# A change to a kernel

A Trainium2 kernel in raw Bass. Each change is traced through the code before it is run; then its result is given, and at the end why.

## The inputs

From the reference program:

~~~python
kernel_name = 'mk_cond_resid_d4_seqx_r2_8cd747'
~~~

The reference program's inputs, by name, type and shape:

~~~text
x: float32 [8, 512, 512]
cond_1024: float32 [8, 512]
mask_Bx1x1xS_ff0: float32 [8, 1, 1, 512]
L0_cond_w_W: float32 [1024, 1024]
L0_cond_w_b: float32 [1024]
L0_cond_wx_W: float32 [512, 512]
L0_cond_wx_b: float32 [512]
L0_cond_wh_W: float32 [512, 512]
L0_cond_wh_b: float32 [512]
L1_cond_Wx: float32 [512, 512]
L1_cond_Wh: float32 [512, 512]
L1_cond_b: float32 [512]
L2_cond_Wx: float32 [512, 512]
L2_cond_Wh: float32 [512, 512]
L2_cond_b: float32 [512]
L3_cond_c_attn_w: float32 [512, 1536]
L3_cond_c_attn_b: float32 [1536]
L3_cond_c_proj_w: float32 [512, 512]
L3_cond_c_proj_b: float32 [512]
L3_cond_uk_w: float32 [512, 512]
L3_cond_uk_b: float32 [512]
L3_cond_uv_w: float32 [512, 512]
L3_cond_uv_b: float32 [512]
~~~

## The kernel

This version passes the check below. Parts that the changes do not touch are left out, as marked.

~~~python
from contextlib import ExitStack
import concourse.bass as bass
from concourse import mybir
F32 = mybir.dt.float32
ALU = mybir.AluOpType
ACT = mybir.ActivationFunctionType
AX = mybir.AxisListType
P = 128
B, T, D = 8, 512, 512
KC = D // P
CH = 16
NCH = T // CH
N = CH * B
ROUNDS = NCH + 4
G0 = 3 * KC
XW = G0 + KC
SLOTS = 2
BIAS_ROWS = [("w_b", 8), ("wh_b", 4), ("wx_b", 4), ("b1", 4), ("b2", 4),
             ("qkv_b", 12), ("proj_b", 4), ("uk_b", 4), ("uv_b", 4)]
BIAS_AT = {}
_at = 0
for _name, _n in BIAS_ROWS:
    BIAS_AT[_name] = _at
    _at += _n
NBIAS = _at
def fills_of(m):
    out = []
    if -1 <= m < NCH - 1:
        out += [(0, g) for g in range(G0)]
    if 0 <= m - 1 < NCH:
        out += [(1, g) for g in range(KC)]
    if 0 <= m - 3 < NCH:
        out += [(2, g) for g in range(KC)]
    return out
def plan(m):
    fills = fills_of(m)
    n = len(fills)
    by_step = [fills[n * s // CH:n * (s + 1) // CH] for s in range(CH)]
    chunk_ops = [[] for _ in range(CH)]
    if m < NCH - 1:
        chunk_ops[0].append(("stage", 0, m + 1))
    at = 1
    for layer, c in ((1, m - 1), (2, m - 3)):
        if 0 <= c < NCH:
            chunk_ops[at].append(("add", layer - 1, c))
            chunk_ops[at + 1].append(("stage", layer, c))
        at += 2
    if 0 <= m - 5 < NCH:
        chunk_ops[at].append(("add", 2, m - 5))
    layers = [l for l, c in ((0, m - 2), (1, m - 4)) if 0 <= c < NCH]
    return {"scan0": 0 <= m < NCH, "scan12": layers, "fills": by_step, "chunk_ops": chunk_ops}
class Mem:
    pass
def clear_signals(nc, mem):
    nc.all_engine_barrier(sems_to_clear=mem.sem_range)
def scan_rounds(nc, mem, sems, first, times):
    plans = [plan(first), plan(first + 1)]
    steps = [(u, t) for u in range(2) for t in range(CH)]
    S = len(steps)
    if times > 1:
        with nc.Fori(0, times) as i:
            scan_block(nc, mem, sems, plans, steps, S, first, i)
            clear_signals(nc, mem)
    else:
        scan_block(nc, mem, sems, plans, steps, S, first, None)
        clear_signals(nc, mem)
def scan_block(nc, mem, sems, plans, steps, S, first, i):
    s = sems
    X, stage, h0, h12, xw0, xw12 = mem.X, mem.stage, mem.h0, mem.h12, mem.xw0, mem.xw12
    def counts(per_step):
        out = [0]
        for u, t in steps:
            out.append(out[-1] + per_step(u, t))
        return out
    n0 = counts(lambda u, t: int(plans[u]["scan0"]))
    n12 = counts(lambda u, t: int(bool(plans[u]["scan12"])))
    nfill = counts(lambda u, t: len(plans[u]["fills"][t]))
    nchunk = counts(lambda u, t: len(plans[u]["chunk_ops"][t]))
    staged = {}
    q = 0
    for u, t in steps:
        for kind, layer, c in plans[u]["chunk_ops"][t]:
            q += 1
            if kind == "stage":
                staged[u, layer] = q
    last_fill = {}
    q = 0
    for u, t in steps:
        for layer, g in plans[u]["fills"][t]:
            q += 1
            last_fill[u, layer] = q
    half = nfill[CH]
    def before(u, t):
        return (u, t - 1) if t else (1 - u, CH - 1)
    with nc.Block(no_gpsimd_drain=True) as block:
        @block.tensor
        def _(pe):
            def main0(n, u, t):
                if n0[n]:
                    pe.wait_ge(s.h0_new, n0[n])
                us, ts = before(u, t)
                for k in range(KC):
                    for j in range(KC):
                        mm = pe.matmul(mem.ps0[32 * j:32 * j + B, 0:G0 // KC * P],
                                       h0[:, us, k, ts, :], mem.wh0[:, k, j, :],
                                       start=(k == 0), stop=(k == KC - 1))
                mm.then_inc(s.main0_done, 1)
            def main12(n, u, t, ks):
                if n12[n] and ks[0] == 0:
                    pe.wait_ge(s.h12_new, n12[n])
                us, ts = before(u, t)
                for k in ks:
                    for l in plans[u]["scan12"]:
                        for j in range(2):
                            at = 32 * (2 * l + j)
                            mm = pe.matmul(mem.ps12[at:at + B, 0:2 * P],
                                           h12[:, us, l, k, ts, :],
                                           mem.wh12[:, l, k, 2 * P * j:2 * P * (j + 1)],
                                           start=(k == 0), stop=(k == KC - 1))
                if ks[-1] == KC - 1:
                    mm.then_inc(s.main12_done, 1)
            fill = 0
            for n, (u, t) in enumerate(steps):
                p = plans[u]
                if p["scan0"]:
                    main0(n, u, t)
                if p["scan12"]:
                    main12(n, u, t, (0, 1))
                if p["scan0"]:
                    pe.wait_ge(s.rows0_copied, n0[n] + 1)
                    for g in range(G0 // KC):
                        mm = pe.transpose(mem.tp0[:, g * P:(g + 1) * P],
                                          mem.rows0[:, g * P:(g + 1) * P], mem.ident[:, :])
                    mm.then_inc(s.turned0, 1)
                if p["scan12"]:
                    main12(n, u, t, (2, 3))
                for layer, g in p["fills"][t]:
                    pe.wait_ge(s.chunk_op, staged[u, layer])
                    if fill >= 2:
                        pe.wait_ge(s.fill_kept, fill - 1)
                    w = mem.wx[layer]
                    for k in range(KC):
                        mm = pe.matmul(mem.fillps[fill % 2][:, 0:N], w[:, k, g * P:(g + 1) * P],
                                       stage[layer][:, k, :], start=(k == 0), stop=(k == KC - 1))
                    mm.then_inc(s.fill_done, 1)
                    fill += 1
                if p["scan12"]:
                    pe.wait_ge(s.rows12_copied, n12[n] + 1)
                    for g in range(2):
                        mm = pe.transpose(mem.tp12[:, g * P:(g + 1) * P],
                                          mem.rows12[:, g * P:(g + 1) * P], mem.ident[:, :])
                    mm.then_inc(s.turned12, 1)
        @block.scalar
        def _(act):
            def tanh12(n, u, t):
                act.wait_ge(s.pre12, n12[n] + 1)
                ls = plans[u]["scan12"]
                l0, l1 = 2 * ls[0], 2 * ls[-1] + 2
                nc.scalar.activation(
                    h12[:, u, :, :, t, :].rearrange("p l (j g) b -> p g (l j) b", g=2)[:, :, l0:l1, :],
                    mem.sum12[:, :, l0:l1, :], ACT.Tanh).then_inc(s.h12_new, 1)
            for n, (u, t) in enumerate(steps):
                p = plans[u]
                if n:
                    v, w = steps[n - 1]
                    if plans[v]["scan12"]:
                        tanh12(n - 1, v, w)
                if n == CH and p["scan12"] and nchunk[CH]:
                    act.wait_ge(s.chunk_op, nchunk[CH])
                if p["scan0"]:
                    act.wait_ge(s.main0_done, n0[n] + 1)
                    nc.scalar.copy(mem.rows0[:, :], mem.ps0[:, 0:G0 // KC * P]).then_inc(s.rows0_copied, 1)
                    act.wait_ge(s.pre0, n0[n] + 1)
                    nc.scalar.activation(mem.gates0[:, :, :], mem.pre0[:, 0:2 * KC, :],
                                         ACT.Sigmoid).then_inc(s.gates0, 1)
                    act.wait_ge(s.memory0, n0[n] + 1)
                    nc.scalar.activation(mem.tanh0[:, :, :], mem.mem0[:, :, :],
                                         ACT.Tanh).then_inc(s.tanh0, 1)
                if p["scan12"]:
                    act.wait_ge(s.main12_done, n12[n] + 1)
                    nc.scalar.copy(mem.rows12[:, :], mem.ps12[:, 0:2 * P]).then_inc(s.rows12_copied, 1)
            u, t = steps[-1]
            if plans[u]["scan12"]:
                tanh12(S - 1, u, t)
        @block.vector
        def _(dve):
            kept = [0]
            def pre12(n, u, t):
                ls = plans[u]["scan12"]
                l0, l1 = 2 * ls[0], 2 * ls[-1] + 2
                dve.wait_ge(s.turned12, n12[n] + 1)
                nc.vector.tensor_tensor(
                    mem.sum12[:, :, l0:l1, :],
                    mem.tp12[:, 0:2 * P].rearrange("p (g j c) -> p g j c", g=2, j=4)[:, :, l0:l1, 0:B],
                    xw12[:, u, :, :, t, :].rearrange("p l (j g) b -> p g (l j) b", g=2)[:, :, l0:l1, :],
                    ALU.add).then_inc(s.pre12, 1)
            def keep_fills(u, t):
                for layer, g in plans[u]["fills"][t]:
                    kept[0] += 1
                    dve.wait_ge(s.fill_done, kept[0])
                    if layer == 0:
                        at = g if g < 2 * KC else g + KC
                        dst = xw0[:, 1 - u, at, :, :]
                        bias = BIAS_AT["w_b"] + g if g < 2 * KC else BIAS_AT["wx_b"] + g - 2 * KC
                    else:
                        dst = xw12[:, 1 - u, layer - 1, g, :, :]
                        bias = BIAS_AT[f"b{layer}"] + g
                    nc.vector.tensor_scalar(
                        dst, mem.fillps[(kept[0] - 1) % 2][:, 0:N].rearrange("p (t b) -> p t b", b=B),
                        mem.biasT[:, bias:bias + 1], None, ALU.add).then_inc(s.fill_kept, 1)
            for n, (u, t) in enumerate(steps):
                p = plans[u]
                if n:
                    v, w = steps[n - 1]
                    if plans[v]["scan12"]:
                        pre12(n - 1, v, w)
                    keep_fills(v, w)
                if n == CH and half:
                    dve.wait_ge(s.fill_kept, half)
                if p["scan0"]:
                    dve.wait_ge(s.turned0, n0[n] + 1)
                    nc.vector.tensor_tensor(
                        mem.pre0[:, :, :],
                        mem.tp0[:, 0:G0 // KC * P].rearrange("p (g c) -> p g c", c=32)[:, :, 0:B],
                        xw0[:, u, 0:G0, t, :], ALU.add).then_inc(s.pre0, 1)
                    dve.wait_ge(s.gates0, n0[n] + 1)
                    nc.vector.tensor_tensor(mem.gated0[:, :, :], mem.gates0[:, 0:KC, :],
                                            mem.pre0[:, 2 * KC:G0, :], ALU.mult).then_inc(s.gated0, 1)
                    dve.wait_ge(s.gated0, n0[n] + 1)
                    nc.vector.tensor_tensor(mem.mem0[:, :, :], mem.gated0[:, :, :],
                                            xw0[:, u, G0:XW, t, :], ALU.add).then_inc(s.memory0, 1)
                    dve.wait_ge(s.tanh0, n0[n] + 1)
                    dve.wait_ge(s.blend0, 2 * n0[n] + 2)
                    nc.vector.tensor_tensor(mem.fresh0[:, :, :], mem.keep0[:, :, :],
                                            mem.tanh0[:, :, :], ALU.mult).then_inc(s.fresh0, 1)
                    dve.wait_ge(s.fresh0, n0[n] + 1)
                    nc.vector.tensor_tensor(h0[:, u, :, t, :], mem.fresh0[:, :, :],
                                            mem.held0[:, :, :], ALU.add).then_inc(s.h0_new, 1)
            u, t = steps[-1]
            if plans[u]["scan12"]:
                pre12(S - 1, u, t)
            keep_fills(u, t)
        @block.gpsimd
        def _(pool):
            def x_chunk(c):
                if i is None:
                    return X[:, :, :, c * CH:(c + 1) * CH]
                return X[:, :, :, bass.ds(i * (2 * CH) + c * CH, CH)]
            done = 0
            for n, (u, t) in enumerate(steps):
                p = plans[u]
                for kind, layer, c in p["chunk_ops"][t]:
                    if kind == "stage":
                        if done:
                            pool.wait_ge(s.chunk_op, done)
                        if u and (0, layer) in last_fill:
                            pool.wait_ge(s.fill_done, last_fill[0, layer])
                        nc.gpsimd.tensor_copy(
                            stage[layer][:, :, :].rearrange("p k (t b) -> p k b t", b=B),
                            x_chunk(c)).then_inc(s.chunk_op, 1)
                    else:
                        if u:
                            if layer == 0:
                                pool.wait_ge(s.h0_new, n0[CH])
                            else:
                                pool.wait_ge(s.h12_new, n12[CH])
                        ring = h0[:, 1 - u, :, :, :] if layer == 0 else h12[:, 1 - u, layer - 1, :, :, :]
                        nc.gpsimd.tensor_tensor(x_chunk(c), x_chunk(c),
                                                ring.rearrange("p k t b -> p k b t"),
                                                ALU.add).then_inc(s.chunk_op, 1)
                    done += 1
                if p["scan0"]:
                    us, ts = before(u, t)
                    if n0[n]:
                        pool.wait_ge(s.h0_new, n0[n])
                    pool.wait_ge(s.gates0, n0[n] + 1)
                    nc.gpsimd.tensor_scalar(mem.keep0[:, :, :], mem.gates0[:, KC:2 * KC, :],
                                            -1.0, 1.0, ALU.mult, ALU.add).then_inc(s.blend0, 1)
                    nc.gpsimd.tensor_tensor(mem.held0[:, :, :], mem.gates0[:, KC:2 * KC, :],
                                            h0[:, us, :, ts, :], ALU.mult).then_inc(s.blend0, 1)
def add_last_chunk(nc, mem):
    with nc.Block(no_gpsimd_drain=True) as block:
        @block.gpsimd
        def _(pool):
            last = mem.X[:, :, :, T - CH:T]
            nc.gpsimd.tensor_tensor(last, last,
                                    mem.h12[:, (NCH - 1) % 2, 1, :, :, :].rearrange("p k t b -> p k b t"), ALU.add)
def setup(nc, mem, sems, a):
    s = sems
    NT = T // P
    tiles = [(b, tc) for b in range(B) for tc in range(NT)]
    loads = []
    for k in range(KC):
        rows = slice(k * P, (k + 1) * P)
        hrows = slice(D + k * P, D + (k + 1) * P)
        for g, src in enumerate((a["w_W"][hrows, 0:D], a["w_W"][hrows, D:2 * D], a["wh_W"][rows, :])):
            loads.append((mem.wh0[:, k, :, g * P:(g + 1) * P], src.rearrange("p (j c) -> p j c", c=P)))
        loads.append((mem.wx[0][:, k, 0:2 * D], a["w_W"][rows, :]))
# ... lines 299 to 304 left out
    XR = 4
    with nc.Block(no_gpsimd_drain=True) as block:
        @block.sync
        def _(sp):
            sp.dma_start(mem.cond_rows[0:B, :], a["cond"]).then_inc(s.small_in, 16)
            for name, n in BIAS_ROWS:
                at = BIAS_AT[name]
                sp.dma_start(mem.bias_rows[at:at + n, :],
                             a[names[name]].rearrange("(r c) -> r c", c=P)).then_inc(s.small_in, 16)
            for q, (b, tc) in enumerate(tiles):
                if q >= XR:
                    sp.wait_ge(s.x_turned, q - XR + 1)
                sp.dma_start(mem.xrows[:, q % XR, :],
                             a["x"][b, tc * P:(tc + 1) * P, :]).then_inc(s.x_in[q % XR], 16)
        @block.scalar
        def _(act):
            for dst, src in loads:
                act.dma_start(dst, src).then_inc(s.weights_in, 16)
            for q, (b, tc) in enumerate(tiles):
                if q % 2:
                    act.wait_ge(s.x_turned, q + 1)
                    nc.scalar.copy(mem.X[:, :, b, tc * P:(tc + 1) * P],
                                   mem.xps[q % 2][:, :].rearrange("p (k t) -> p k t", k=KC)).then_inc(s.x_kept1, 1)
            act.wait_ge(s.weights_in, 16 * len(loads))
        @block.gpsimd
        def _(pool):
            nc.gpsimd.memset(mem.ident[:, :], 0.0).then_inc(s.ident, 1)
            pool.wait_ge(s.ident, 1)
            nc.gpsimd.affine_select(out=mem.ident[:, :], in_=mem.ident[:, :], compare_op=ALU.not_equal,
                                    fill=1.0, base=0, pattern=[[-1, P]],
                                    channel_multiplier=1).then_inc(s.ident, 1)
            nc.gpsimd.memset(mem.xw0[:, :, G0 - KC:G0, :, :], 0.0).then_inc(s.zeroed, 1)
            pool.wait_ge(s.x_kept0, len(tiles) // 2)
            pool.wait_ge(s.x_kept1, len(tiles) // 2)
            nc.gpsimd.tensor_copy(mem.stage[0][:, :, :].rearrange("p k (t b) -> p k b t", b=B),
                                  mem.X[:, :, :, 0:CH]).then_inc(s.chunk_op, 1)
        @block.tensor
        def _(pe):
            pe.wait_ge(s.ident, 2)
            pe.wait_ge(s.small_in, 16 * (1 + len(BIAS_ROWS)))
            for k in range(KC):
                pe.transpose(mem.fillps[0][:, B * k:B * (k + 1)],
                             mem.cond_rows[0:B, k * P:(k + 1) * P], mem.ident[0:B, 0:B])
            pe.transpose(mem.fillps[1][:, 0:NBIAS], mem.bias_rows[0:NBIAS, :],
                         mem.ident[0:NBIAS, 0:NBIAS]).then_inc(s.small_turned, 1)
            for q in range(len(tiles)):
                pe.wait_ge(s.x_in[q % XR], 16 * (q // XR + 1))
                if q >= 2:
                    pe.wait_ge(s.x_kept0 if q % 2 == 0 else s.x_kept1, q // 2)
                for k in range(KC):
                    mm = pe.transpose(mem.xps[q % 2][:, k * P:(k + 1) * P],
                                      mem.xrows[:, q % XR, k * P:(k + 1) * P], mem.ident[:, :])
                mm.then_inc(s.x_turned, 1)
            pe.wait_ge(s.weights_in, 16 * len(loads))
            pe.wait_ge(s.chunk_op, 1)
            pe.wait_ge(s.small_kept, 1)
            for f, (layer, g) in enumerate(fills_of(-1)):
                if f >= 2:
                    pe.wait_ge(s.fill_kept, f - 1)
                for k in range(KC):
                    mm = pe.matmul(mem.fillps[f % 2][:, 0:N], mem.wx[0][:, k, g * P:(g + 1) * P],
                                   mem.stage[0][:, k, :], start=(k == 0), stop=(k == KC - 1))
                mm.then_inc(s.fill_done, 1)
        @block.vector
        def _(dve):
            nc.vector.memset(mem.ps0[:, :], 0.0)
            nc.vector.memset(mem.ps12[:, :], 0.0)
            dve.wait_ge(s.small_turned, 1)
            nc.vector.tensor_copy(mem.biasT[:, :], mem.fillps[1][:, 0:NBIAS]).then_inc(s.bias_kept, 1)
            cond = mem.fillps[0][:, 0:B * KC].rearrange("p (k b) -> p k b", b=B)
            nc.vector.tensor_copy(mem.h0[:, 1, :, CH - 1, :], cond)
            nc.vector.tensor_copy(mem.h12[:, 1, 0, :, CH - 1, :], cond)
            nc.vector.tensor_copy(mem.h12[:, 1, 1, :, CH - 1, :], cond)
            nc.vector.tensor_copy(mem.condT[:, :, :], cond).then_inc(s.small_kept, 1)
            dve.wait_ge(s.bias_kept, 1)
            dve.wait_ge(s.zeroed, 1)
            for slot in range(SLOTS):
                for g in range(KC):
                    at = BIAS_AT["wh_b"] + g
                    addend = mem.xw0[:, slot, G0 - KC + g, :, :]
                    nc.vector.tensor_scalar(addend, addend, mem.biasT[:, at:at + 1], None, ALU.add)
            for q, (b, tc) in enumerate(tiles):
                if q % 2 == 0:
                    dve.wait_ge(s.x_turned, q + 1)
                    nc.vector.tensor_copy(mem.X[:, :, b, tc * P:(tc + 1) * P],
                                          mem.xps[q % 2][:, :].rearrange("p (k t) -> p k t", k=KC)).then_inc(s.x_kept0, 1)
            for f, (layer, g) in enumerate(fills_of(-1)):
                dve.wait_ge(s.fill_done, f + 1)
                at = g if g < 2 * KC else g + KC
                bias = BIAS_AT["w_b"] + g if g < 2 * KC else BIAS_AT["wx_b"] + g - 2 * KC
                nc.vector.tensor_scalar(mem.xw0[:, 0, at, :, :],
                                        mem.fillps[f % 2][:, 0:N].rearrange("p (t b) -> p t b", b=B),
                                        mem.biasT[:, bias:bias + 1], None, ALU.add).then_inc(s.fill_kept, 1)
HG = 4
HPG = 4
HD = P // HPG
QC = T // P
UNITS = HG * QC
RING = 3
LAG = 2
PER_TURN = [4, 2, 1, 1]
TURNS = [HPG // n + 1 for n in PER_TURN]
EXTRAS = 2
FAR = 32
MASK_OUT = -10000.0
FAR_DOWN = -1.0e30
LOWEST = -3.0e38
TRI = [0, P, 3 * P, 6 * P, 10 * P]
def attention_setup(nc, mem, sems, a):
    s = sems
    uk_rows, uv_rows = mem.probsT[:, 0, :, :], mem.probsT[:, 1, :, :]
    ukT, uvT = mem.probsT[:, 2, :, :], mem.probsT[:, 3, :, :]
    turns = [(rows, dst, o, k) for rows, dst in ((uk_rows, ukT), (uv_rows, uvT)) for k in range(KC) for o in range(KC)]
    NTURN = len(turns) // KC
    with nc.Block(no_gpsimd_drain=True) as block:
        @block.sync
        def _(sp):
            sp.dma_start(uk_rows, a["uk_w"].rearrange("(o p) n -> p o n", p=P)).then_inc(s.image_in, 16)
            sp.dma_start(uv_rows, a["uv_w"].rearrange("(o p) n -> p o n", p=P)).then_inc(s.image_in, 16)
            sp.dma_start(mem.row_biases[0:1, 0, :],
                         a["qkv_b"][2 * D:3 * D].rearrange("(o n) -> o n", o=1)).then_inc(s.small_in, 16)
            sp.dma_start(mem.row_biases[0:1, 1, :],
                         a["proj_b"].rearrange("(o n) -> o n", o=1)).then_inc(s.small_in, 16)
            sp.dma_start(mem.w_qkv[:, :, :], a["qkv_w"].rearrange("(k p) n -> p k n", p=P)).then_inc(s.weights_in, 16)
            sp.dma_start(mem.w_proj[:, :, :], a["proj_w"].rearrange("(k p) n -> p k n", p=P)).then_inc(s.weights_in, 16)
            sp.wait_ge(s.weights_in, 32)
        @block.gpsimd
        def _(pool):
            nc.gpsimd.memset(mem.ones[:, :], 1.0).then_inc(s.ident, 1)
            nc.gpsimd.memset(mem.drop_masked[:, :], 0.0).then_inc(s.zeroed, 1)
            nc.gpsimd.memset(mem.drop_kept[:, :], LOWEST).then_inc(s.zeroed, 1)
            pool.wait_ge(s.zeroed, 2)
            nc.gpsimd.affine_select(out=mem.drop_masked[:, :], in_=mem.drop_masked[:, :],
                                    compare_op=ALU.is_ge, fill=FAR_DOWN, base=0,
                                    pattern=[[-1, P]], channel_multiplier=1).then_inc(s.zeroed, 1)
            nc.gpsimd.affine_select(out=mem.drop_kept[:, :], in_=mem.drop_kept[:, :],
                                    compare_op=ALU.is_ge, fill=0.0, base=0,
                                    pattern=[[-1, P]], channel_multiplier=1).then_inc(s.zeroed, 1)
            nc.gpsimd.memset(mem.probs_extra[:, :], 0.0)
            nc.gpsimd.memset(mem.head_wide[:, :], 0.0).then_inc(s.head_wide, 1)
            nc.gpsimd.memset(mem.k_image[:, :, :, :], 0.0).then_inc(s.image_zero, 1)
            nc.gpsimd.memset(mem.v_image[:, :, :, :], 0.0).then_inc(s.image_zero, 1)
        @block.tensor
        def _(pe):
            pe.wait_ge(s.ident, 1)
            pe.wait_ge(s.small_in, 32)
            for q in range(2):
                mm = pe.matmul(mem.banks[q][:, :], mem.ones[0:1, :], mem.row_biases[0:1, q, :],
                               start=True, stop=True)
            mm.then_inc(s.rows_made, 1)
            pe.wait_ge(s.head_wide, 2)
            pe.transpose(mem.banks[6][:, 0:P], mem.head_wide[:, :], mem.ident[:, :]).then_inc(s.head_turned, 1)
            pe.wait_ge(s.image_in, 32)
            for q in range(NTURN):
                if q >= 2:
                    pe.wait_ge(s.turn_kept, q - 1)
                for r in range(KC):
                    rows, dst, o, k = turns[q * KC + r]
                    mm = pe.transpose(mem.banks[2 + q % 2][:, o * P:(o + 1) * P],
                                      rows[:, o, k * P:(k + 1) * P], mem.ident[:, :])
                mm.then_inc(s.turned, 1)
            pe.wait_ge(s.turn_kept, NTURN)
            for q, wT in enumerate((ukT, uvT)):
                for o in range(KC):
                    for k in range(KC):
                        mm = pe.matmul(mem.banks[4 + q][:, B * o:B * (o + 1)],
                                       wT[:, k, o * P:(o + 1) * P], mem.condT[:, k, :],
                                       start=(k == 0), stop=(k == KC - 1))
            mm.then_inc(s.image_made, 1)
        @block.vector
        def _(dve):
            nc.vector.memset(mem.head_rows[:, :], 0.0).then_inc(s.head_zero, 1)
            dve.wait_ge(s.head_zero, 1)
            dve.wait_ge(s.head_wide, 1)
            for g in range(HPG):
                nc.vector.memset(mem.head_rows[HD * g:HD * (g + 1), g:g + 1], 1.0)
                ins = nc.vector.memset(mem.head_wide[HD * g:HD * (g + 1), :].rearrange("p (q c) -> p q c", q=QC)[:, :, EXTRAS * g], 1.0)
            ins.then_inc(s.head_wide, 1)
            nc.vector.memset(mem.tail_sum[:, :], 0.0)
            dve.wait_ge(s.head_turned, 1)
            nc.vector.tensor_copy(mem.head_block[:, :], mem.banks[6][:, 0:P])
            dve.wait_ge(s.rows_made, 1)
            for q in range(2):
                nc.vector.tensor_copy(mem.bias_tiles[:, q, :], mem.banks[q][:, :])
            for q in range(NTURN):
                dve.wait_ge(s.turned, q + 1)
                _, dst, _, k = turns[q * KC]
                nc.vector.tensor_copy(dst[:, k, :], mem.banks[2 + q % 2][:, :]).then_inc(s.turn_kept, 1)
            dve.wait_ge(s.image_made, 1)
            dve.wait_ge(s.image_zero, 2)
            for q, (dst, name) in enumerate(((mem.k_image, "uk_b"), (mem.v_image, "uv_b"))):
                for hg in range(HG):
                    for g in range(HPG):
                        rows = slice(HD * g, HD * (g + 1))
                        col = BIAS_AT[name] + hg
                        nc.vector.tensor_scalar(dst[rows, :, hg, g], mem.banks[4 + q][rows, B * hg:B * (hg + 1)],
                                                mem.biasT[rows, col:col + 1], None, ALU.add)
            at = BIAS_AT["qkv_b"]
            nc.vector.tensor_scalar(mem.q_bias[:, :], mem.biasT[:, at:at + HG], HD ** -0.5, None, ALU.mult)
def attention_pair(nc, mem, sems, a, out, pair):
# ... lines 505 to 520 left out
    PRODUCTS = len(place)
    HEADS = HPG * UNITS
    TURNED = turned_by[-1]
    def batch(u):
        return bass.ds(pair * 2 + u, 1)
    def group_ended(i):
        v = i - LAG
        return units[v][0] if 0 <= v < UNITS and units[v][1] == QC - 1 else None
    with nc.Block(no_gpsimd_drain=True) as block:
        @block.sync
        def _(sp):
            for u in range(2):
                if u:
                    sp.wait_ge(s.rows_made, u)
                sp.dma_start(mem.mask_row[0:1, :], a["mask"][batch(u), :]).then_inc(s.small_in, 16)
            for u in range(2):
                for tc in range(QC):
                    sp.wait_ge(s.out_rows, QC * u + tc + 1)
                    sp.dma_start(out[batch(u), tc * P:(tc + 1) * P, :].rearrange("o t n -> (o t) n"),
                                 mem.out_rows[:, tc % 2, :]).then_inc(s.out_sent[tc % 2], 16)
            sp.wait_ge(s.out_sent[0], 16 * QC)
            sp.wait_ge(s.out_sent[1], 16 * QC)
# ... lines 543 to 575 left out
            def scores(i):
                hg, qc = units[i]
                n = P * (qc + 1)
                pe.wait_ge(s.queries_alone, UNITS * u + i + 1)
                for g in range(HPG):
                    if i:
                        pe.wait_ge(s.scores_read, HEADS * u + HPG * (i - 1) + g + 1)
                    pe.matmul(mem.banks[g][:, 0:n], mem.q_alone[:, i % 2, g, :],
                              mem.kT[:, hg % 2, 0:n], start=True, stop=True).then_inc(s.scores_done, 1)
# ... lines 585 to 673 left out
        @block.scalar
        def _(act):
            def exps(i):
                n = P * (units[i][1] + 1)
                act.wait_ge(s.maxima_ready, UNITS * u + i + 1)
                nc.scalar.activation(mem.probs[:, i % RING, :, 0], mem.neg_max[:, i % RING, :], ACT.Exp,
                                     bias=mem.masked_max[:, 0:1])
                for g in range(HPG):
                    row = mem.probs[:, i % RING, g, 1:EXTRAS + n]
                    nc.scalar.activation(row, row, ACT.Exp, bias=mem.neg_max[:, i % RING, g:g + 1],
                                         accum_out=mem.sums[:, i % RING, g:g + 1]).then_inc(s.exps_done, 1)
            def keep_turn(v):
                hg, qc = units[v]
                if qc == 0 and (u or hg):
                    act.wait_ge(s.weighed, HG * u + hg)
                n, per = qc + 1, PER_TURN[qc]
                for r in range(TURNS[qc]):
                    q = turned_by[v] + r
                    act.wait_ge(s.turned, TURNED * u + q + 1)
                    bank = mem.banks[4 + q % 2]
                    if r < HPG // per:
                        nc.scalar.copy(mem.probsT[:, per * r:per * (r + 1), 0:n, qc * P:(qc + 1) * P],
                                       bank[:, 0:per * n * P].rearrange("p (h k q) -> p h k q", h=per, k=n)).then_inc(s.turn_kept, 1)
                    else:
                        rows = slice(FAR * qc, FAR * qc + EXTRAS * HPG)
                        nc.scalar.copy(mem.probs_extra[rows, qc * P:(qc + 1) * P],
                                       bank[rows, 0:P]).then_inc(s.turn_kept, 1)
            for u in range(2):
                if u:
                    act.wait_ge(s.projecting, 2 * u)
                nc.scalar.copy(mem.xT[:, :, :], mem.X[:, :, batch(u), :].rearrange("p k o t -> p k (o t)")).then_inc(s.x_in_place, 1)
                act.wait_ge(s.masked_ready, u + 1)
                for qc in range(QC - 1):
                    nc.scalar.activation(mem.hidden_rows[:, qc, (qc + 1) * P:T], mem.masked_all[:, (qc + 1) * P:T], ACT.Exp,
                                         bias=mem.neg_masked[:, 0:1], accum_out=mem.tail_sum[:, qc:qc + 1])
                nc.scalar.activation(mem.hidden_col[:, :], mem.masked_col[:, :], ACT.Exp,
                                     bias=mem.neg_masked[:, 0:1]).then_inc(s.hidden_exp, 1)
                for i in range(UNITS + LAG):
                    if 1 <= i <= UNITS:
                        exps(i - 1)
                    if i >= LAG:
                        keep_turn(i - LAG)
        @block.vector
        def _(dve):
# ... lines 718 to 770 left out
            def normalise(i):
# ... lines 772 to 774 left out
                nc.vector.scalar_tensor_tensor(out=mem.sums[:, slot, :], in0=mem.probs[:, slot, :, 0],
                                               scalar=mem.tail_sum[:, qc:qc + 1], in1=mem.sums[:, slot, :],
                                               op0=ALU.mult, op1=ALU.add).then_inc(s.scales, 1)
                dve.wait_ge(s.scales, 2 * UNITS * u + 2 * i + 1)
                nc.vector.reciprocal(mem.scales[:, slot, :], mem.sums[:, slot, :]).then_inc(s.scales, 1)
# ... lines 780 to 789 left out
            for u in range(2):
                dve.wait_ge(s.rows_made, u + 1)
                nc.vector.tensor_scalar(mem.masked_all[:, :], mem.banks[7][:, :], MASK_OUT, None,
                                        ALU.add).then_inc(s.mask_made, 1)
                nc.vector.tensor_copy(mem.mask_all[:, :], mem.banks[7][:, :]).then_inc(s.mask_made, 1)
                nc.vector.tensor_scalar(mem.masked_col[:, :], mem.banks[4][:, 0:QC], MASK_OUT, None, ALU.add)
# ... lines 796 to 800 left out
                for qc in range(QC):
# ... lines 802 to 806 left out
                    ins = nc.vector.tensor_tensor(mem.replacing[:, qc, :], mem.masked_all[:, n:n + P],
                                                  mem.drop_kept[:, :], ALU.add)
                ins.then_inc(s.addends_ready, 1)
                dve.wait_ge(s.addends_ready, u + 1)
# ... lines 811 to 817 left out
                for kc in range(1, QC):
                    dst = mem.hidden_w[:, kc - 1, :].rearrange("p (q g e) -> p q g e", q=QC, e=EXTRAS)[:, 0:kc, 0:HPG, 0]
                    nc.vector.tensor_copy(dst, mem.hidden_col[:, kc:kc + 1].unsqueeze(2).to_broadcast([P, kc, HPG]))
                dve.wait_ge(s.image_kept, u + 1)
                for i in range(UNITS + LAG + 2):
# ... lines 823 to 826 left out
                    if i < UNITS:
                        for job in at_step[i]:
                            keep(u, *job)
                    elif u == 0 and i < UNITS + len(early):
                        keep(1, *early[i - UNITS])
                    hg = group_ended(i - 1) if i else None
                    if hg is not None:
                        dve.wait_ge(s.weighed, HG * u + hg + 1)
                        nc.vector.tensor_copy(mem.attnT[:, hg, :], mem.banks[7][:, :]).then_inc(s.weighed_kept, 1)
                for tc in range(QC):
# ... lines 837 to 839 left out
                    nc.vector.tensor_tensor(mem.out_rows[:, tc % 2, :], mem.banks[tc][:, :],
                                            mem.bias_tiles[:, 1, :], ALU.add).then_inc(s.out_rows, 1)
        @block.gpsimd
        def _(pool):
            def queries_alone(i):
                hg, qc = units[i]
                pool.wait_ge(s.product_kept, PRODUCTS * u + place["q", hg] + 1)
                if i >= 2:
                    pool.wait_ge(s.scores_done, HEADS * u + HPG * (i - 1))
                nc.gpsimd.tensor_tensor(mem.q_alone[:, i % 2, :, :],
                                        mem.qT[:, qc * P:(qc + 1) * P].unsqueeze(1).to_broadcast([P, HPG, P]),
                                        mem.head_rows[:, :].unsqueeze(2).to_broadcast([P, HPG, P]),
                                        ALU.mult).then_inc(s.queries_alone, 1)
            for u in range(2):
                if u:
                    pool.wait_ge(s.product_done, PRODUCTS * u)
                nc.gpsimd.tensor_copy(mem.k_image_b[:, :, :], mem.k_image[:, batch(u), :, :].rearrange("p o h g -> p (o h) g")).then_inc(s.image_b, 1)
                if u:
                    pool.wait_ge(s.projecting, 2 * u)
                nc.gpsimd.memset(mem.widened[:, :, :], 0.0).then_inc(s.wide_zero, 1)
                pool.wait_ge(s.wide_zero, u + 1)
                nc.gpsimd.tensor_copy(
                    mem.v_image_wide[:, :, :].rearrange("p h (q g e) -> p h q g e", q=QC, e=EXTRAS)[:, :, :, 0:HPG, 1],
                    mem.v_image[:, batch(u), :, :].rearrange("p o h g -> p (o h) g").unsqueeze(2).to_broadcast([P, HG, QC, HPG])).then_inc(s.image_b, 1)
                for i in range(UNITS):
                    queries_alone(i)
class Signals:
    def __init__(self, sem):
        self.all = []
        def new(name):
            self.all.append(sem(name))
            return self.all[-1]
        self.small_in = new("small_in")
        self.weights_in = new("weights_in")
# ... lines 874 to 880 left out
        self.x_kept1 = new("x_kept1")
        self.h0_new = new("h0_new")
        self.h12_new = new("h12_new")
        self.main0_done = new("main0_done")
        self.main12_done = new("main12_done")
# ... lines 886 to 888 left out
        self.turned12 = new("turned12")
        self.pre0 = new("pre0")
        self.pre12 = new("pre12")
        self.gates0 = new("gates0")
        self.gated0 = new("gated0")
        self.memory0 = new("memory0")
        self.tanh0 = new("tanh0")
        self.blend0 = new("blend0")
        self.fresh0 = new("fresh0")
        self.fill_done = new("fill_done")
        self.fill_kept = new("fill_kept")
        self.chunk_op = new("chunk_op")
        self.image_in = new("image_in")
        self.rows_made = new("rows_made")
# ... lines 903 to 935 left out
def build(nc, a, out):
    mem = Mem()
    with ExitStack() as ctx:
        def sb(stack, name, shape):
            return stack.enter_context(nc.sbuf_tensor(name, shape, F32))
        def bank(name):
            return ctx.enter_context(nc.psum_tensor(name, [P, 512], F32))
        sems = Signals(lambda name: ctx.enter_context(nc.semaphore(name)))
        nums = [x.num for x in sems.all]
        assert nums == list(range(nums[0], nums[0] + len(nums)))
        mem.sem_range = range(nums[0], nums[-1] + 1)
        banks = [bank(f"bank{q}") for q in range(8)]
        mem.ps0, mem.ps12, mem.tp0, mem.tp12 = banks[0:4]
        mem.fillps = banks[4:6]
        mem.xps = banks[6:8]
        mem.X = sb(ctx, "X", [P, KC, B, T])
        mem.ident = sb(ctx, "ident", [P, P])
        mem.biasT = sb(ctx, "biasT", [P, NBIAS])
        mem.condT = sb(ctx, "condT", [P, KC, B])
        mem.banks = banks
        with ExitStack() as scan:
            mem.h0 = sb(scan, "h0", [P, SLOTS, KC, CH, B])
            mem.h12 = sb(scan, "h12", [P, SLOTS, 2, KC, CH, B])
            mem.wh0 = sb(scan, "wh0", [P, KC, KC, G0 // KC * P])
            mem.wx = [sb(scan, "wx0", [P, KC, 3 * D]), sb(scan, "wx1", [P, KC, D]), sb(scan, "wx2", [P, KC, D])]
            mem.wh12 = sb(scan, "wh12", [P, 2, KC, D])
            mem.xw0 = sb(scan, "xw0", [P, SLOTS, XW, CH, B])
            mem.xw12 = sb(scan, "xw12", [P, SLOTS, 2, KC, CH, B])
            mem.stage = [sb(scan, f"stage{l}", [P, KC, N]) for l in range(3)]
            mem.rows0 = sb(scan, "rows0", [P, G0 // KC * P])
            mem.rows12 = sb(scan, "rows12", [P, 2 * P])
            mem.pre0 = sb(scan, "pre0_sb", [P, G0, B])
            mem.gates0 = sb(scan, "gates0_sb", [P, 2 * KC, B])
            mem.gated0 = sb(scan, "gated0_sb", [P, KC, B])
            mem.mem0 = sb(scan, "mem0", [P, KC, B])
            mem.tanh0 = sb(scan, "tanh0_sb", [P, KC, B])
            mem.keep0 = sb(scan, "keep0", [P, KC, B])
            mem.held0 = sb(scan, "held0", [P, KC, B])
            mem.fresh0 = sb(scan, "fresh0_sb", [P, KC, B])
            mem.sum12 = sb(scan, "sum12", [P, 2, 4, B])
            with ExitStack() as load:
                mem.xrows = sb(load, "xrows", [P, 4, D])
                mem.bias_rows = sb(load, "bias_rows", [P, P])
                mem.cond_rows = sb(load, "cond_rows", [P, D])
                setup(nc, mem, sems, a)
                clear_signals(nc, mem)
            m = 0
            while m < ROUNDS:
                times = (NCH - 2 - m) // 2 if m == 6 else 1
                scan_rounds(nc, mem, sems, m, times)
                m += 2 * times
            add_last_chunk(nc, mem)
            clear_signals(nc, mem)
        mem.w_qkv = sb(ctx, "w_qkv", [P, KC, 3 * D])
        mem.w_proj = sb(ctx, "w_proj", [P, KC, D])
        mem.bias_tiles = sb(ctx, "bias_tiles", [P, 2, D])
        mem.drop_masked = sb(ctx, "drop_masked", [P, P])
        mem.drop_kept = sb(ctx, "drop_kept", [P, P])
        mem.ones = sb(ctx, "ones", [P, P])
        mem.k_image = sb(ctx, "k_image", [P, B, HG, HPG])
        mem.v_image = sb(ctx, "v_image", [P, B, HG, HPG])
        mem.head_rows = sb(ctx, "head_rows", [P, HPG])
        mem.q_bias = sb(ctx, "q_bias", [P, HG])
        mem.probsT = sb(ctx, "probsT", [P, HPG, QC, T])
        mem.xT = sb(ctx, "xT", [P, KC, T])
        mem.row_biases = mem.xT[:, 0:2, :]
        mem.probs_extra = sb(ctx, "probs_extra", [P, T])
        mem.head_block = sb(ctx, "head_block", [P, P])
        mem.tail_sum = sb(ctx, "tail_sum", [P, QC])
        mem.head_wide = mem.xT[:, 2, 0:P]
        mem.q_alone = sb(ctx, "q_alone", [P, 2, HPG, P])
        attention_setup(nc, mem, sems, a)
        clear_signals(nc, mem)
        mem.qT = sb(ctx, "qT", [P, T])
        mem.kT = sb(ctx, "kT", [P, 2, T])
        mem.v = sb(ctx, "v", [P, QC, D])
        mem.attnT = sb(ctx, "attnT", [P, HG, T])
        mem.probs = sb(ctx, "probs", [P, RING, HPG, EXTRAS + T])
        mem.extras = sb(ctx, "extras", [P, RING, HPG * EXTRAS])
        mem.mask_row = sb(ctx, "mask_row", [P, T])
        mem.mask_all = mem.v[:, 0, :]
        mem.widened = mem.attnT[:, 0:2, :]
        mem.v_image_wide = mem.attnT[:, 0, :].rearrange("p (h c) -> p h c", h=HG)
        mem.hidden_w = mem.attnT[:, 1, 0:(QC - 1) * P].rearrange("p (k c) -> p k c", k=QC - 1)
        mem.hidden_rows = mem.probs[:, RING - 1, :, :]
        mem.masked_all = mem.attnT[:, 3, :]
        mem.hidden_v = mem.attnT[:, 3, :]
        mem.masked_col = sb(ctx, "masked_col", [P, QC])
        mem.hidden_col = sb(ctx, "hidden_col", [P, QC])
        mem.neg_masked = sb(ctx, "neg_masked", [P, 1])
        mem.masked_max = sb(ctx, "masked_max", [P, 1])
        mem.addends = sb(ctx, "addends", [P, TRI[-1]])
        mem.replacing = sb(ctx, "replacing", [P, QC, P])
        mem.image_scores = sb(ctx, "image_scores", [P, 2, HPG * QC])
        mem.k_image_b = sb(ctx, "k_image_b", [P, HG, HPG])
        mem.v_extra = sb(ctx, "v_extra", [P, HG, P])
        mem.maxima = sb(ctx, "maxima", [P, RING, HPG])
        mem.top = sb(ctx, "top_sb", [P, HPG])
        mem.neg_max = sb(ctx, "neg_max", [P, RING, HPG])
        mem.sums = sb(ctx, "sums", [P, RING, HPG])
        mem.scales = sb(ctx, "scales_sb", [P, RING, HPG])
        mem.out_rows = mem.probs[:, 0:1, 0:2, 0:T].rearrange("p r g t -> p (r g) t")
# ... lines 1038 to 1040 left out
_INPUTS = {"x": "x", "cond": "cond_1024", "mask": "mask_Bx1x1xS_ff0",
# ... lines 1042 to 1047 left out
def kernel(**inputs):
# ... lines 1049 to 1054 left out
    for short, name in _INPUTS.items():
        v = _np.ascontiguousarray(inputs[name])
        arrays[f"in_{name}_dram"] = v
        args[short] = nc.dram_tensor(f"in_{name}_dram", v.shape, _mybir.dt.from_np(v.dtype), kind="ExternalInput").ap()
    args["mask"] = args["mask"].rearrange("b o1 o2 t -> (b o1 o2) t")
    out = nc.dram_tensor("out_0_dram", (8, 512, 512), _mybir.dt.float32, kind="ExternalOutput").ap()
    build(nc, args, out)
    r = _run(nc, [arrays], core_ids=[0])
    return r.results[0]["out_0_dram"]
~~~

## The check

Each version is built for the chip and then run in the instruction-level simulator with its race detector on. The run must end, and the outputs must be finite and agree with the reference within bounds. A version can fail by a data race, a semaphore race, a deadlock, NaN or inf, wrong values, a read of memory that it has not written, or a refusal by the build. The simulator fills memory that was never written with NaN and refuses most reads of bytes that still belong to an earlier tile.

## Change 1, to the kernel above

~~~diff
--- before.py
+++ after.py
@@ -8,13 +8,15 @@
 P = 128
 B, T, D = 8, 512, 512
 KC = D // P
-CH = 16
+CH = 8
 NCH = T // CH
 N = CH * B
 ROUNDS = NCH + 4
 G0 = 3 * KC
 XW = G0 + KC
 SLOTS = 2
+PER_BLOCK = 4
+RAMP = 8
 BIAS_ROWS = [("w_b", 8), ("wh_b", 4), ("wx_b", 4), ("b1", 4), ("b2", 4),
              ("qkv_b", 12), ("proj_b", 4), ("uk_b", 4), ("uv_b", 4)]
 BIAS_AT = {}
@@ -54,8 +56,8 @@
 def clear_signals(nc, mem):
     nc.all_engine_barrier(sems_to_clear=mem.sem_range)
 def scan_rounds(nc, mem, sems, first, times):
-    plans = [plan(first), plan(first + 1)]
-    steps = [(u, t) for u in range(2) for t in range(CH)]
+    plans = [plan(first + u) for u in range(PER_BLOCK)]
+    steps = [(u, t) for u in range(PER_BLOCK) for t in range(CH)]
     S = len(steps)
     if times > 1:
         with nc.Fori(0, times) as i:
@@ -89,9 +91,8 @@
         for layer, g in plans[u]["fills"][t]:
             q += 1
             last_fill[u, layer] = q
-    half = nfill[CH]
     def before(u, t):
-        return (u, t - 1) if t else (1 - u, CH - 1)
+        return (u % 2, t - 1) if t else (1 - u % 2, CH - 1)
     with nc.Block(no_gpsimd_drain=True) as block:
         @block.tensor
         def _(pe):
@@ -119,7 +120,6 @@
                                            start=(k == 0), stop=(k == KC - 1))
                 if ks[-1] == KC - 1:
                     mm.then_inc(s.main12_done, 1)
-            fill = 0
             for n, (u, t) in enumerate(steps):
                 p = plans[u]
                 if p["scan0"]:
@@ -134,16 +134,15 @@
                     mm.then_inc(s.turned0, 1)
                 if p["scan12"]:
                     main12(n, u, t, (2, 3))
-                for layer, g in p["fills"][t]:
+                if n >= 2 and p["fills"][t] and nfill[n - 1]:
+                    pe.wait_ge(s.fill_kept, nfill[n - 1])
+                for f, (layer, g) in enumerate(p["fills"][t]):
                     pe.wait_ge(s.chunk_op, staged[u, layer])
-                    if fill >= 2:
-                        pe.wait_ge(s.fill_kept, fill - 1)
                     w = mem.wx[layer]
                     for k in range(KC):
-                        mm = pe.matmul(mem.fillps[fill % 2][:, 0:N], w[:, k, g * P:(g + 1) * P],
+                        mm = pe.matmul(mem.fillps[n % 2][:, f * N:(f + 1) * N], w[:, k, g * P:(g + 1) * P],
                                        stage[layer][:, k, :], start=(k == 0), stop=(k == KC - 1))
                     mm.then_inc(s.fill_done, 1)
-                    fill += 1
                 if p["scan12"]:
                     pe.wait_ge(s.rows12_copied, n12[n] + 1)
                     for g in range(2):
@@ -157,7 +156,7 @@
                 ls = plans[u]["scan12"]
                 l0, l1 = 2 * ls[0], 2 * ls[-1] + 2
                 nc.scalar.activation(
-                    h12[:, u, :, :, t, :].rearrange("p l (j g) b -> p g (l j) b", g=2)[:, :, l0:l1, :],
+                    h12[:, u % 2, :, :, t, :].rearrange("p l (j g) b -> p g (l j) b", g=2)[:, :, l0:l1, :],
                     mem.sum12[:, :, l0:l1, :], ACT.Tanh).then_inc(s.h12_new, 1)
             for n, (u, t) in enumerate(steps):
                 p = plans[u]
@@ -165,8 +164,8 @@
                     v, w = steps[n - 1]
                     if plans[v]["scan12"]:
                         tanh12(n - 1, v, w)
-                if n == CH and p["scan12"] and nchunk[CH]:
-                    act.wait_ge(s.chunk_op, nchunk[CH])
+                if n and t == 0 and p["scan12"] and nchunk[n]:
+                    act.wait_ge(s.chunk_op, nchunk[n])
                 if p["scan0"]:
                     act.wait_ge(s.main0_done, n0[n] + 1)
                     nc.scalar.copy(mem.rows0[:, :], mem.ps0[:, 0:G0 // KC * P]).then_inc(s.rows0_copied, 1)
@@ -192,21 +191,21 @@
                 nc.vector.tensor_tensor(
                     mem.sum12[:, :, l0:l1, :],
                     mem.tp12[:, 0:2 * P].rearrange("p (g j c) -> p g j c", g=2, j=4)[:, :, l0:l1, 0:B],
-                    xw12[:, u, :, :, t, :].rearrange("p l (j g) b -> p g (l j) b", g=2)[:, :, l0:l1, :],
+                    xw12[:, u % 2, :, :, t, :].rearrange("p l (j g) b -> p g (l j) b", g=2)[:, :, l0:l1, :],
                     ALU.add).then_inc(s.pre12, 1)
-            def keep_fills(u, t):
-                for layer, g in plans[u]["fills"][t]:
+            def keep_fills(n, u, t):
+                for f, (layer, g) in enumerate(plans[u]["fills"][t]):
                     kept[0] += 1
                     dve.wait_ge(s.fill_done, kept[0])
                     if layer == 0:
                         at = g if g < 2 * KC else g + KC
-                        dst = xw0[:, 1 - u, at, :, :]
+                        dst = xw0[:, 1 - u % 2, at, :, :]
                         bias = BIAS_AT["w_b"] + g if g < 2 * KC else BIAS_AT["wx_b"] + g - 2 * KC
                     else:
-                        dst = xw12[:, 1 - u, layer - 1, g, :, :]
+                        dst = xw12[:, 1 - u % 2, layer - 1, g, :, :]
                         bias = BIAS_AT[f"b{layer}"] + g
                     nc.vector.tensor_scalar(
-                        dst, mem.fillps[(kept[0] - 1) % 2][:, 0:N].rearrange("p (t b) -> p t b", b=B),
+                        dst, mem.fillps[n % 2][:, f * N:(f + 1) * N].rearrange("p (t b) -> p t b", b=B),
                         mem.biasT[:, bias:bias + 1], None, ALU.add).then_inc(s.fill_kept, 1)
             for n, (u, t) in enumerate(steps):
                 p = plans[u]
@@ -214,38 +213,38 @@
                     v, w = steps[n - 1]
                     if plans[v]["scan12"]:
                         pre12(n - 1, v, w)
-                    keep_fills(v, w)
-                if n == CH and half:
-                    dve.wait_ge(s.fill_kept, half)
+                    keep_fills(n - 1, v, w)
+                if n and t == 0 and nfill[n]:
+                    dve.wait_ge(s.fill_kept, nfill[n])
                 if p["scan0"]:
                     dve.wait_ge(s.turned0, n0[n] + 1)
                     nc.vector.tensor_tensor(
                         mem.pre0[:, :, :],
                         mem.tp0[:, 0:G0 // KC * P].rearrange("p (g c) -> p g c", c=32)[:, :, 0:B],
-                        xw0[:, u, 0:G0, t, :], ALU.add).then_inc(s.pre0, 1)
+                        xw0[:, u % 2, 0:G0, t, :], ALU.add).then_inc(s.pre0, 1)
                     dve.wait_ge(s.gates0, n0[n] + 1)
                     nc.vector.tensor_tensor(mem.gated0[:, :, :], mem.gates0[:, 0:KC, :],
                                             mem.pre0[:, 2 * KC:G0, :], ALU.mult).then_inc(s.gated0, 1)
                     dve.wait_ge(s.gated0, n0[n] + 1)
                     nc.vector.tensor_tensor(mem.mem0[:, :, :], mem.gated0[:, :, :],
-                                            xw0[:, u, G0:XW, t, :], ALU.add).then_inc(s.memory0, 1)
+                                            xw0[:, u % 2, G0:XW, t, :], ALU.add).then_inc(s.memory0, 1)
                     dve.wait_ge(s.tanh0, n0[n] + 1)
                     dve.wait_ge(s.blend0, 2 * n0[n] + 2)
                     nc.vector.tensor_tensor(mem.fresh0[:, :, :], mem.keep0[:, :, :],
                                             mem.tanh0[:, :, :], ALU.mult).then_inc(s.fresh0, 1)
                     dve.wait_ge(s.fresh0, n0[n] + 1)
-                    nc.vector.tensor_tensor(h0[:, u, :, t, :], mem.fresh0[:, :, :],
+                    nc.vector.tensor_tensor(h0[:, u % 2, :, t, :], mem.fresh0[:, :, :],
                                             mem.held0[:, :, :], ALU.add).then_inc(s.h0_new, 1)
             u, t = steps[-1]
             if plans[u]["scan12"]:
                 pre12(S - 1, u, t)
-            keep_fills(u, t)
+            keep_fills(S - 1, u, t)
         @block.gpsimd
         def _(pool):
             def x_chunk(c):
                 if i is None:
                     return X[:, :, :, c * CH:(c + 1) * CH]
-                return X[:, :, :, bass.ds(i * (2 * CH) + c * CH, CH)]
+                return X[:, :, :, bass.ds(i * (PER_BLOCK * CH) + c * CH, CH)]
             done = 0
             for n, (u, t) in enumerate(steps):
                 p = plans[u]
@@ -253,18 +252,18 @@
                     if kind == "stage":
                         if done:
                             pool.wait_ge(s.chunk_op, done)
-                        if u and (0, layer) in last_fill:
-                            pool.wait_ge(s.fill_done, last_fill[0, layer])
+                        if u and (u - 1, layer) in last_fill:
+                            pool.wait_ge(s.fill_done, last_fill[u - 1, layer])
                         nc.gpsimd.tensor_copy(
                             stage[layer][:, :, :].rearrange("p k (t b) -> p k b t", b=B),
                             x_chunk(c)).then_inc(s.chunk_op, 1)
                     else:
                         if u:
                             if layer == 0:
-                                pool.wait_ge(s.h0_new, n0[CH])
+                                pool.wait_ge(s.h0_new, n0[CH * u])
                             else:
-                                pool.wait_ge(s.h12_new, n12[CH])
-                        ring = h0[:, 1 - u, :, :, :] if layer == 0 else h12[:, 1 - u, layer - 1, :, :, :]
+                                pool.wait_ge(s.h12_new, n12[CH * u])
+                        ring = h0[:, 1 - u % 2, :, :, :] if layer == 0 else h12[:, 1 - u % 2, layer - 1, :, :, :]
                         nc.gpsimd.tensor_tensor(x_chunk(c), x_chunk(c),
                                                 ring.rearrange("p k t b -> p k b t"),
                                                 ALU.add).then_inc(s.chunk_op, 1)
@@ -981,9 +980,9 @@
                 clear_signals(nc, mem)
             m = 0
             while m < ROUNDS:
-                times = (NCH - 2 - m) // 2 if m == 6 else 1
+                times = (NCH - 1 - m) // PER_BLOCK if m == RAMP else 1
                 scan_rounds(nc, mem, sems, m, times)
-                m += 2 * times
+                m += PER_BLOCK * times
             add_last_chunk(nc, mem)
             clear_signals(nc, mem)
         mem.w_qkv = sb(ctx, "w_qkv", [P, KC, 3 * D])
~~~

### Trace

1. Hunks in order.
- Constants: `CH` 16 to 8, so NCH 64, N 64, ROUNDS 68. New `PER_BLOCK = 4`, `RAMP = 8`.
- `scan_rounds`: four plans and 32 steps per block.
- `before`: slot by `u % 2`. `half` is removed.
- PE fills: bank `fillps[n % 2]`, columns `f * N`. One `fill_kept` wait per step replaces the per-fill wait.
- ACT: h12 slot `u % 2`, and a `chunk_op` wait at each round start.
- DVE: xw0, xw12 and h0 slots by parity. `keep_fills` reads `fillps[n % 2]`. `fill_kept` wait at each round start.
- Pool: `x_chunk` stride, `last_fill[u - 1, layer]`, and h waits on `n0[CH * u]` and `n12[CH * u]`.
- `build`: new trip count.

2. Do the rounds cover everything? m = 0 and 4 run once. m = 8 gives times = 55 // 4 = 13, covering rounds 8 to 59. Then 60 and 64 run once, ending at 68. In the loop, every round has m < 63 and m - 5 >= 3, so four plans per trip have one shape. The X start is `i * 32 + c * 8`; the last trip starts at 12 * 32 = 384 and c reaches 12, so the top start is 480, and 488 <= 512. The count closes.

3. Slot parity: every block's first round is a multiple of 4, so `u % 2` equals m % 2. The cond rows sit in slot 1, step CH-1. Layer 0 starts at m = 0, h12 layer 0 at m = 2 and h12 layer 1 at m = 4, all in slot 0, and all read slot 1, step 7 first. The `l0:l1` range keeps an inactive layer untouched. The last round, 67, writes slot 1, and `add_last_chunk` reads (64 - 1) % 2 = 1. Closed.

4. Fill space: a full round has 20 fills, with boundaries 0,2,5,7,10,12,15,17,20, so at most 3 per step. 3 * 64 = 192 fp32 columns fit one bank of 512. Each group ends before the next starts on PE, and the columns are disjoint, so the next `start` clears only bits of finished sums. Values hold.

5. Reuse of a fill bank: at step n PE waits for `nfill[n - 1]`, every fill through step n-2. The bank `n % 2` was last filled at step n-2 or earlier. For n < 2 a barrier precedes. Reuse closes.

6. Can DVE read a bank while PE still writes it? At step n-1 with two fills, DVE waits only for `fill_done >= kept`, which the first fill meets, then reads columns 0:64. PE may still write columns 64:128 of that bank. Where scan12 runs, `pre12(n - 1)` first waits for `turned12`, which PE raises after all fills of the step; the Trainium skill (TensorE) says matmuls complete in program order, so that closes rounds 2 onward. Rounds 0 and 1 have no scan12. Round 0 step 1 has fills 1 and 2 and no such wait. The Trainium skill's PSUM page calls a same bank and quadrant access by two engines a collision, whatever the columns. This is a real missing order. In time, DVE first runs the pre0, gates, tanh and h0 chain while PE runs eight small matmuls, so actual overlap is uncertain. The bytes themselves do not overlap.

7. Stage reuse: Pool waits for `last_fill[u - 1, layer]` before overwriting stage. For u = 1..3, that is the preceding round. With u = 0 the barrier covers it. xw0 slot writes in round u go to the other parity; its last reads, round u-1, precede on DVE, where h0 of that round was chained by semaphores. For xw12, `pre12` of the previous step comes before `keep_fills`, and its wait for `turned12` covers the last reads, through `rows12_copied` and the wait for `pre12` in `tanh12`. Nothing found.

8. Ring reads by Pool: adds in round u read slot `1 - u % 2`, written in round u-1. The wait `n0[CH * u]` covers it. Overwriting that slot in round u+1: DVE h0 needs `blend0` from Pool at that step, after the round's adds on Pool. ACT waits for `nchunk[n]`. Closed.

9. Do fill waits stay satisfiable with eight steps per round? PE at step t waits for `staged[u, layer]`. Stage 0 is at t = 0, stage 1 at t = 2, stage 2 at t = 4. Full round: layer 1 fills are indices 12 to 15, starting at t = 5; layer 2 starts at index 16, t = 6. Both stages are earlier, so fine. Rounds 1 and 2 have 16 fills, two per step, layer 1 from t = 6. Fine.

10. The first round without layer 0 fills: m = 63. `-1 <= m < NCH - 1` is false, while `m - 1 = 62` and `m - 3 = 60` are valid. fills = 8, so `fills[8 * s // 8 : ...]` gives one per step, and fill (1, 0) falls at t = 0. `scan0` is still true, as 63 < 64. `chunk_ops` has add at 1 and stage layer 1 at 2.

11. Numbers in block first = 60. Rounds 60, 61 and 62 have six chunk ops each, 18 in all. Round 63, u = 3, has no stage 0: add is op 19 at t = 1, stage layer 1 is op 20 at t = 2. So `staged[3, 1]` = 20. At n = 24, PE does main0, turns rows0 (`turned0` = 25), main12, then stops at `pe.wait_ge(s.chunk_op, 20)`.

12. Can Pool reach op 20? At n = 24 it needs `gates0 >= 25`, which ACT supplies from `turned0` 25 through DVE. At n = 25 it does op 19 after `h0_new >= 24`, then enters scan0 and waits for `gates0 >= 26`. That needs ACT `main0_done >= 26`, which PE raises in main0 of n = 25, after the fill at n = 24. PE waits for Pool's op 20, and Pool's op 20 lies behind gates0 26. A cycle with no other incrementer: only Pool raises `chunk_op` in a scan block.

13. Against the old constants: at CH = 16, round 31 has 8 fills over 16 steps, at t = 1, 3 and so on. The fill at t = 1 comes after `turned0` of t = 1, so Pool finishes t = 1 and reaches the stage at t = 2 ahead of its scan0. That has exactly one step of room; halving CH moves the fill to t = 0 and removes it. The disagreement with the passing code is resolved.

14. Rounds 64 to 67: no scan0, so Pool is not tied to PE's step; fills at t = 0 of round 64 wait for a stage Pool can reach. No second cycle.

15. Ranking: the cycle in round 63 occurs on every schedule. The bank sharing in rounds 0 and 1 is met earlier but depends on timing or on how strictly banks are compared. The forecast is a hang in the block that starts at round 60, with PE on `chunk_op >= 20` and Pool on `gates0 >= 26`.

Verdict before the run: it deadlocks (chance of passing: 3 in 100).

### Result

The version failed with a data race.

~~~text
PsumBankConflict: PSUM bank conflict (core 0): DVE READ(bank5) and the earlier PE WRITE(bank5) both use PSUM bank 5, partitions 0-31, and nothing orders them: the earlier instruction is PE instruction #231 and engine DVE is only synchronized with PE instructions through #227.
Prior Instruction I-617 :  PE Matmult out=[dt.float32@bank5_set+64:[[512, 128], [1, 64]]] in=[dt.float32@stage0_set+192:[[256, 128], [1, 64]], dt.float32@wx0_set+4864:[[6144, 128], [1, 128]]] start_tensor_calc=False stop_tensor_calc=True tile_size=(128, 128) tile_position=(0, 0)  update:S[fill_done]++1
Current Instruction I-2061 : DVE TensorScalarPtr wait:S[fill_done]>=2 out=[dt.float32@xw0_set+1088:[[2048, 128], [1, 64]]] in=[dt.float32@bank5_set:[[512, 128], [1, 64]], dt.float32@biasT_set+1:[[48, 128], [1, 1]]] op0=AluOpType.add reverse0=False op1=AluOpType.bypass reverse1=False apply_transpose=False is_tensor_scalar_addr=False is_scalar_tensor_tensor=False is_tensor_tensor_scan=False negate_second_output=False  update:S[fill_kept]++1
~~~

## Trying a fix

Step 6 found it: round 0, step 1; PE #231 writes fill g = 2 at bank5+64, while DVE's `fill_done>=2` reaches only #227, fill g = 1. DVE must await the step's last fill. Step 12's separate cycle also needs layer 1 staged one step earlier.

~~~diff
--- before.py
+++ after.py
@@ -42,5 +42,5 @@
     if m < NCH - 1:
         chunk_ops[0].append(("stage", 0, m + 1))
-    at = 1
+    at = 1 if m < NCH - 1 else 0
     for layer, c in ((1, m - 1), (2, m - 3)):
         if 0 <= c < NCH:
@@ -197,5 +197,5 @@
                 for f, (layer, g) in enumerate(plans[u]["fills"][t]):
                     kept[0] += 1
-                    dve.wait_ge(s.fill_done, kept[0])
+                    dve.wait_ge(s.fill_done, nfill[n + 1])
                     if layer == 0:
                         at = g if g < 2 * KC else g + KC
~~~

`nfill[n + 1]` counts every fill of step n, so DVE reads bank `n % 2` only after PE has left it; PE returns two steps later, behind `fill_kept`. From round 63 the chunk operations start at t = 0: op 20 then lies at t = 1 and needs only `gates0` 25, raised from work ahead of PE's waiting fill. Counts per round stay unchanged. The risk is an order that the first message hid, perhaps in the four-round blocks; a pass is likely. Chance of passing: 85 in 100.

The patched version passed the check.

The run confirms that the two hunks together pass; neither was tested alone, and the patched version was not run on a chip. The patch cures the fault. In rounds 0 and 1 it gives up DVE's reading of a step's first fill while PE writes the next; from round 2 on `turned12` already ruled that out.

The forecast's "needs only `gates0` 25" is false: op 20 also waits for `chunk_op` 19 and, through `last_fill[2, 1]`, for round 62's layer 1 fills. Both precede the waiting fill. The forecast's "From round 63 the chunk operations start at t = 0" holds only for rounds 63 and 64: in rounds 65 to 67 the first one is at t = 2 or 4.

## Why change 1 failed

The rule is in the message and in the Trainium skill's PSUM page: two engines on one bank and quadrant need an order, whatever the columns. Before the change, successive fills alternated banks and `fill_kept` guarded the reuse, so a wait for one fill covered the whole bank.

A real overlap would be a collision on a chip. Whether it occurs here is unclear: DVE reads only after the step's chain ending in `h0_new`, by which time PE's few matmuls are likely done.

The trace in hindsight. Step 6 found the exact place, round 0 step 1, with the right rule, and then set it aside with "actual overlap is uncertain". Step 15 ranked it below the hang because it "depends on timing or on how strictly banks are compared". The check asks for an order, not for an overlap in time. On that test the conflict is as certain as the cycle, and round 0 comes long before round 63.

The cycle of steps 10 to 13 recounts correctly, but no run showed it, since the race came first. The patched version does not have it: `at = 1 if m < NCH - 1 else 0` puts round 63's layer 1 stage at t = 1. That restores the one step of room that step 13 counts in the kernel before the change.

To carry over. When a change packs several matmul results into one PSUM bank, check that each read is ordered with every write to that bank and quadrant, before it or after it, and not only with the write of its own columns. Judge it by whether a semaphore or a barrier orders the pair, and rank faults certain under that test by which comes first in the program.
